# A change to a kernel

A Trainium2 kernel in raw Bass. Each change is traced through the code before it is run; then its result is given, and at the end why.

## The inputs

From the reference program:

~~~python
kernel_name = 'mk_macaron_d2_jaxref_r8_0b451f'
~~~

The reference program's inputs, by name, type and shape:

~~~text
L0_attn_x: float32 [4, 1024, 128]
L0_attn_w_qkv: float32 [384, 128]
L0_attn_b_qkv: float32 [384]
L0_attn_w_proj: float32 [128, 128]
L0_attn_b_proj: float32 [128]
L0_ffn_router_w: float32 [8, 128]
L0_ffn_w_gate: float32 [8, 256, 128]
L0_ffn_w_up: float32 [8, 256, 128]
L0_ffn_w_down: float32 [8, 128, 256]
L1_attn_Wq: float32 [16, 128, 8]
L1_attn_Wk: float32 [16, 128, 8]
L1_attn_Wv: float32 [16, 128, 8]
L1_attn_gn_weight: float32 [128]
L1_attn_gn_bias: float32 [128]
L1_attn_Wout: float32 [128, 128]
L1_ffn_w_gate: float32 [352, 128]
L1_ffn_w_up: float32 [352, 128]
L1_ffn_w_down: float32 [128, 352]
~~~

## The kernel

This version passes the check below. Parts that the changes do not touch are left out, as marked.

~~~python
import concourse.bass as bass
from concourse import mybir
from contextlib import ExitStack
F32 = mybir.dt.float32
F32R = mybir.dt.float32r
BF16 = mybir.dt.bfloat16
I32 = mybir.dt.int32
ALU = mybir.AluOpType
ACT = mybir.ActivationFunctionType
AX = mybir.AxisListType
P = 128
BATCH, SEQ, C = 4, 1024, 128
TOKENS = BATCH * SEQ
TILES = TOKENS // P
GT = 4
GROUPS = TILES // GT
GW = GT * P
# ... lines 18 to 24 left out
BT = SEQ // P
# ... lines 26 to 28 left out
JH = 4
HG = HEADS // JH
AG = BATCH * HG
SLOTS = 3
INNER, FB = 352, 16
NB_C, NB_I = C // FB, INNER // FB
CHUNKS = [(lo, min(P, INNER - lo)) for lo in range(0, INNER, P)]
# ... lines 36 to 47 left out
def macaron(nc, a, out, upto):
    ctx = ExitStack()
    with ctx:
        def sb(name, shape, dt=F32):
            return ctx.enter_context(nc.sbuf_tensor(name, shape, dt))
        x = sb("x", [P, TILES, C])
# ... lines 54 to 63 left out
        def bank(n, count=1):
            return PS[:, n * BANK:(n + count) * BANK]
# ... lines 66 to 69 left out
        wd = sb("wd", [P, EXPERTS * FCH, C])
# ... lines 71 to 75 left out
        xT, V = plane, plane[:, :].rearrange("p (t c) -> p t c", c=C)
# ... lines 77 to 86 left out
        probs = sb("probs", [P, 2, JH, GW])
        wg_raw, wu_raw = (probs[:, k, :, :].rearrange("p j w -> p (j w)") for k in range(2))
        qkf = probs[:, 0, :, :].rearrange("p (u k) w -> p u k w", u=2)
        rest = probs[:, 1, :, :].rearrange("p (u k) w -> p u k w", u=2)
        oT = probs[:, 0, 0:2, :]
        wqkv = sb("wqkv", [P, 3 * C])
        wproj = sb("wproj", [P, C])
        b_qk = sb("b_qk", [P, 2])
        b_v = sb("b_v", [P, C])
        b_proj = sb("b_proj", [P, C])
        ident_b = sb("ident_b", [P, P], BF16)
        qk = sb("qk", [P, SLOTS, 2, JH, SEQ], BF16)
# ... lines 99 to 105 left out
        space = qk[:, :, :, :, :].rearrange("p s k j w -> p (s k j w)").bitcast(F32)
# ... lines 107 to 112 left out
        wdT = sb("wdT", [P, len(CHUNKS), C])
# ... lines 114 to 134 left out
        kconst = probs[:, :, :, :].rearrange("p a j w -> p (a j w)")
        at = [0]
# ... lines 137 to 139 left out
        k_decay, k_row, k_col = const(HEADS * P), const(JH), const(JH * C).rearrange("p (j c) -> p j c", j=JH)
        k_qd, k_kd, k_blk, k_avg, k_g128 = const(P), const(C), const(C), const(C), const(1)
        wret = sb("wret", [P, 3 * C])
        wout = sb("wout", [P, C])
        gn = sb("gn", [P, 2])
        ld = stage_sems(ctx, nc, "ld", "fp4 ret wret x_first x_half x_rest w wd small ident half att ones ident_b whi wlo stored")
        ln = stage_sems(ctx, nc, "ln", "stats link rstd")
        moe = {n: stage_sems(ctx, nc, f"moe{n}", "xn xT_ps xTf xT hi lo logit_ps logits shifted exped gu silu0 silu h y x_acc")
               for n in (0, 2)}
        att = stage_sems(ctx, nc, "att", "xn xT_ps xTf qk_ps qkf_half qkv qkf rest1 part2 parts V to_dram loaded filled read neg_step "
                    "neg_p neg_rows scoredT exped pad Vg pv evac rec on oT_ps oT proj biased added")
        fw = stage_sems(ctx, nc, "fw", "zero q t_ps t")
        ffn = stage_sems(ctx, nc, "ffn", "link t_inv t_over t_exp t_step t_code xq xT_ps xT gu silu0 silu h "
                    "h_inv h_over h_exp h_step h_code hq hT_ps hT y added")
        ret = stage_sems(ctx, nc, "ret", "step xn xT_ps xT proj pj masked vm scoreT decayed state o_ps o update moments "
                    "averaged gvar grstd cn y added")
        dve_step = ctx.enter_context(nc.semaphore("dve_step"))
        split = nc.dram_tensor("split", (2, PARTS, C, TOKENS), BF16, kind="Internal").ap()
# ... lines 158 to 162 left out
        def more(g):
            return not isinstance(g, int) or g + 1 < GROUPS
# ... lines 165 to 179 left out
        def ln_finish(pool, n, g):
            link = Chain(pool, ln["link"])
            link.turn((n * GROUPS + g) * LN_LINKS)
            st = stats[:, bass.ds(g * GT, GT), :]
            tt = pool.tensor_tensor
            pool.wait_ge(ln["stats"], n * GROUPS + g + 1)
            tt(ln_a[:, :], st[:, :, 1], st[:, :, 4], ALU.add)
            tt(ln_b[:, :], st[:, :, 1], st[:, :, 4], ALU.subtract)
            link(tt(ln_c[:, :], st[:, :, 2], st[:, :, 5], ALU.add))
            tt(mean[:, bass.ds(g * GT, GT)], ln_a[:, :], ln_half[:, :], ALU.mult)
# ... lines 190 to 192 left out
            link(tt(ln_c[:, :], ln_c[:, :], ln_eps[:, :], ALU.add))
            link(tt(ln_c[:, :], ln_c[:, :], ln_b[:, :], ALU.add))
            last = tt(rstd[:, bass.ds(g * GT, GT)], ln_c[:, :], neg_half[:, 0:GT], ALU.pow)
            last.then_inc(ln["rstd"], 1)
            pool.wait_ge(ln["rstd"], n * GROUPS + g + 1)
        def normalise(dve, dst, n, g, done):
            t = g * GT
            dve.wait_ge(ln["rstd"], n * GROUPS + g + 1)
            for j in range(GT):
                last = dve.tensor_scalar(dst[:, j * P:(j + 1) * P], x[:, t + j, :], mean[:, bass.ds(t + j, 1)],
                                         rstd[:, bass.ds(t + j, 1)], ALU.subtract, ALU.mult)
            last.then_inc(done, 1)
        def moe_pe(pe, n):
# ... lines 206 to 212 left out
            def logits(g, u):
                if more(g):
# ... lines 215 to 223 left out
            def gate_up(g, e, ready):
                for f in range(FCH):
                    w = slice((e * FCH + f) * P, (e * FCH + f + 1) * P)
                    if ready is not None:
                        pe.wait_ge(s["h"], ready + f)
                    for lhs_hi, lhs_lo, b in ((wg_hi, wg_lo, f), (wu_hi, wu_lo, 2 + f)):
                        hi, lo = (t[:, bass.ds(g % 2 * GW, GW)] for t in (xT_hi, xT_lo))
                        pe.matmul(bank(b), lhs_hi[:, w], hi, start=True, stop=False)
                        pe.matmul(bank(b), lhs_hi[:, w], lo, start=False, stop=False)
                        last = pe.matmul(bank(b), lhs_lo[:, w], hi, start=False, stop=True)
                    last.then_inc(s["gu"], 1)
            def down(g, e):
                q = g * EXPERTS + e
                pe.wait_ge(s["h"], FCH * (q + 1))
                wait(pe, s["x_acc"], q)
                for j in range(GT):
                    for f in range(FCH):
                        last = pe.matmul(bank(4 + e % 2)[:, j * P:(j + 1) * P],
                                         h[:, FCH * (e % 2) + f, j * P:(j + 1) * P],
                                         wd[:, e * FCH + f, :], start=(f == 0), stop=(f == FCH - 1))
                last.then_inc(s["y"], 1)
            def group(g, last_group):
                for e in range(EXPERTS):
                    q = g * EXPERTS + e + 1
                    if e + 1 < EXPERTS:
                        gate_up(g, e + 1, FCH * (q - 1) + 1)
                    elif not last_group:
                        pe.wait_ge(s["lo"], g + 2)
                        gate_up(g + 1, 0, FCH * (q - 1) + 1)
                    down(g, e)
            if n == 0:
                pe.wait_ge(ld["wlo"], 2)
                pe.wait_ge(ld["wd"], 16)
            pe.wait_ge(s["lo"], 1)
            gate_up(0, 0, None)
            group(0, False)
            with pe.Fori(1, GROUPS - 1) as g:
                group(g, False)
            group(GROUPS - 1, True)
        def moe_act(act, n):
            s = moe[n]
            def copy(g, u):
                act.wait_ge(s["xT_ps"], g + 1)
                wait(act, s["logit_ps"], g - 1)
                act.activation(xTf[:, u, :], bank(6 + u), ACT.Copy).then_inc(s["xTf"], 1)
                act.activation(xT[:, bass.ds(g * GW, GW)], bank(6 + u), ACT.Copy).then_inc(s["xT"], 1)
            rolled(act, copy)
            if n == 0:
                act.wait_ge(ld["w"], 32)
                act.activation(wg_hi[:, :], wg_raw, ACT.Copy).then_inc(ld["whi"], 1)
                act.activation(wu_hi[:, :], wu_raw, ACT.Copy).then_inc(ld["whi"], 1)
            for k in range(2):
                act.wait_ge(s["shifted"], k + 1)
                act.activation(rt[3][:, :, :], rt[0][:, :, :], ACT.Exp).then_inc(s["exped"], 1)
            def high(g):
                act.wait_ge(s["xT"], g + 1)
                act.activation(xT_hi[:, bass.ds(g % 2 * GW, GW)], xT[:, bass.ds(g * GW, GW)], ACT.Copy).then_inc(s["hi"], 1)
            def group(g, last_group):
                for e in range(EXPERTS):
                    q = g * EXPERTS + e
                    for f in range(FCH):
                        act.wait_ge(s["gu"], FCH * q + f + 1)
                        wait(act, s["h"], FCH * q)
                        act.activation(sg[:, f, :], bank(f), ACT.Silu).then_inc(s["silu"], 1)
                    if e == 0 and not last_group:
                        high(g + 1)
            high(0)
            act.activation(sg[:, 0, 0:1], xT[:, 0:1], ACT.Silu).then_inc(s["silu0"], 1)
            act.wait_ge(s["silu0"], 1)
            group(0, False)
            with act.Fori(1, GROUPS - 1) as g:
                group(g, False)
            group(GROUPS - 1, True)
        def moe_pool(pool, n):
            s = moe[n]
            if n == 0:
                with pool.Fori(0, GROUPS) as g:
                    ln_finish(pool, 0, g)
                pool.wait_ge(ld["whi"], 2)
                pool.tensor_tensor(wg_lo[:, :], wg_raw, wg_hi[:, :].bitcast(F32), ALU.subtract).then_inc(ld["wlo"], 1)
                pool.tensor_tensor(wu_lo[:, :], wu_raw, wu_hi[:, :].bitcast(F32), ALU.subtract).then_inc(ld["wlo"], 1)
            def low(g):
                pool.wait_ge(s["hi"], g + 1)
                pool.tensor_tensor(xT_lo[:, bass.ds(g % 2 * GW, GW)], xT[:, bass.ds(g * GW, GW)],
# ... lines 308 to 313 stand in the diff
            ln_finish(pool, n + 1, GROUPS - 2)
            ln_finish(pool, n + 1, GROUPS - 1)
        def route(dve, chain, s):
            def b(v):
                return v[:, :].unsqueeze(2).to_broadcast([P, TILES, EXPERTS])
            S, G, T0, T1, T2, T3 = scores, gates, rt[0], rt[1], rt[2], rt[3]
            m, mult, top = rv[0], rv[1], rv[2]
            src = S
            for k in range(2):
                tt = lambda o, i0, i1, op: chain(dve.tensor_tensor(o, i0, i1, op))
                chain(dve.tensor_reduce(m[:, :], src[:, :, :], AX.X, ALU.max))
                chain(dve.tensor_scalar(T2[:, :, :].bitcast(I32), S[:, :, :].bitcast(I32), 0x7FFFFFFF, None, ALU.bitwise_and))
                tt(T2[:, :, :], T2[:, :, :], b(m), ALU.max)
                tt(T3[:, :, :], b(m), S[:, :, :], ALU.subtract)
                chain(dve.scalar_tensor_tensor(T2[:, :, :], T2[:, :, :], JITTER, T3[:, :, :], ALU.mult, ALU.is_ge))
                dve.tensor_tensor(T0[:, :, :], src[:, :, :], b(m), ALU.subtract).then_inc(s["shifted"], 1)
                dve.wait_ge(s["exped"], k + 1)
                tt(T2[:, :, :], T2[:, :, :], T3[:, :, :], ALU.mult)
                chain(dve.tensor_reduce(mult[:, :], T2[:, :, :], AX.X, ALU.add))
                chain(dve.reciprocal(mult[:, :], mult[:, :]))
                tt(T2[:, :, :], src[:, :, :], b(m), ALU.is_equal)
                tt(T2[:, :, :], T2[:, :, :], rank[:, :, :], ALU.mult)
                chain(dve.tensor_reduce(top[:, :], T2[:, :, :], AX.X, ALU.max))
                tt(T2[:, :, :], rank[:, :, :], b(top), ALU.is_equal)
                if k == 0:
                    tt(G[:, :, :], T2[:, :, :], b(mult), ALU.mult)
                    chain(dve.tensor_scalar(T3[:, :, :], T2[:, :, :], -1.0, 1.0, ALU.mult, ALU.add))
                    tt(T3[:, :, :], T3[:, :, :], S[:, :, :], ALU.mult)
                    chain(dve.scalar_tensor_tensor(T1[:, :, :], T2[:, :, :], MASKED, T3[:, :, :], ALU.mult, ALU.add))
                    src = T1
                else:
                    tt(T2[:, :, :], T2[:, :, :], b(mult), ALU.mult)
                    tt(G[:, :, :], G[:, :, :], T2[:, :, :], ALU.add)
                    dve.tensor_scalar(G[:, :, :], G[:, :, :], 0.5, None, ALU.mult).then_inc(s["x_acc"], 1)
        def moe_dve(dve, chain, n, beside=iter(())):
            s = moe[n]
            def tokens(g, u):
                wait(dve, s["xT_ps"], g - 1)
                normalise(dve, xn[:, u, :], n, g, s["xn"])
            def logits(g, u):
                if more(g):
                    tokens(g + 1, 1 - u)
                dve.wait_ge(s["logit_ps"], g + 1)
                dve.tensor_copy(scores[:, bass.ds(g * GT, GT), :],
                                bank(4 + u)[:, 0:GT * EXPERTS].rearrange("p (t e) -> p t e", e=EXPERTS)
                                ).then_inc(s["logits"], 1)
            tokens(0, 0)
            rolled(dve, logits)
            dve.wait_ge(s["logits"], GROUPS)
            route(dve, chain, s)
            dve.wait_ge(s["x_acc"], 1)
            def hidden(q, e):
                for f in range(FCH):
                    dve.wait_ge(s["silu"], FCH * q + f + 1)
                    dve.tensor_tensor(h[:, FCH * (e % 2) + f, :], sg[:, f, :], bank(2 + f), ALU.mult).then_inc(s["h"], 1)
            def add(g, e):
                q = g * EXPERTS + e
                dve.wait_ge(s["y"], q + 1)
                dve.wait_ge(s["x_acc"], q + 1)
                for j in range(GT):
                    t = g * GT + j
                    last = dve.scalar_tensor_tensor(x[:, t, :], bank(4 + e % 2)[:, j * P:(j + 1) * P],
                                                    gates[:, t, e:e + 1], x[:, t, :], ALU.mult, ALU.add)
                last.then_inc(s["x_acc"], 1)
                if e == 0 and later(g, 1):
                    ln_stats(dve, g - 1)
            def group(g, last_group):
                for e in range(EXPERTS):
                    q = g * EXPERTS + e
                    if e + 1 < EXPERTS or not last_group:
                        wait(dve, s["y"], q)
                        hidden(q + 1, (e + 1) % EXPERTS)
                    add(g, e)
                    if isinstance(g, int):
                        next(beside, None)
                        next(beside, None)
            hidden(0, 0)
            group(0, False)
            with dve.Fori(1, GROUPS - 1) as g:
                group(g, False)
# ... lines 394 to 423 left out
        def att_prep_pe(pe):
# ... lines 425 to 431 left out
            def project(g, u):
                if more(g):
# ... lines 434 to 437 left out
                for k in range(2):
                    pe.matmul(bank(2 * k + u), wqkv[:, k * C:(k + 1) * C], xTf[:, u, :], start=True, stop=True
                              ).then_inc(s["qk_ps"], 1)
                for j in range(GT):
                    last = pe.matmul(bank(4 + u)[:, j * P:(j + 1) * P], xTf[:, u, j * P:(j + 1) * P],
                                     wqkv[:, 2 * C:3 * C], start=True, stop=True)
# ... lines 444 to 446 left out
        def att_prep_act(act):
# ... lines 448 to 455 left out
            def turn(g, u):
                if more(g):
                    copy(g + 1, 1 - u)
                wait(act, s["parts"], g - 1)
                for k in range(2):
                    act.wait_ge(s["qk_ps"], 2 * g + k + 1)
                    act.activation(qkf[:, u, k, :], bank(2 * k + u), ACT.Identity, bias=b_qk[:, k:k + 1]).then_inc(s["qkf_half"], 1)
# ... lines 463 to 478 left out
        def att_prep_dve(dve):
# ... lines 480 to 487 left out
            def turn(g, u):
                if more(g):
# ... lines 490 to 493 left out
                dve.tensor_tensor(V[:, bass.ds(g * GT, GT), :], bank(4 + u).rearrange("p (t c) -> p t c", c=C),
                                  b_v[:, :].unsqueeze(1).to_broadcast([P, GT, C]), ALU.add).then_inc(s["V"], 1)
# ... lines 496 to 498 left out
        def att_prep_sp(sp):
            s = att
            def turn(g, u):
                if isinstance(g, int) and g == GROUPS - 2:
                    sp.wait_ge(s["to_dram"], 32 * (SEQ // GW))
                    sp.wait_ge(ld["ones"], 1)
                    att_load(sp, 0)
                sp.wait_ge(s["parts"], g + 1)
                for k in range(2):
                    sp.dma_start(split[k, :, :, bass.ds(g * GW, GW)].rearrange("i c w -> c i w"),
                                 parts[:, u, :, k, :]).then_inc(s["to_dram"], 16)
            rolled(sp, turn)
        def att_load(sp, i):
            slot, b, hg = i % SLOTS, i // HG, i % HG
            for k in range(2):
                for n in range(PARTS * PARTS):
                    part = n // PARTS if k == 0 else n % PARTS
                    src = split[k, part, bass.ds(hg * JH * HD, JH * HD), bass.ds(b * SEQ, SEQ)]
                    sp.dma_start(qk[n * HD:(n + 1) * HD, bass.ds(slot, 1), k, :, :].rearrange("d o j w -> d (o j) w"),
                                 src.rearrange("(j d) w -> d j w", d=HD)).then_inc(att["loaded"], 16)
        LOADS = 2 * PARTS * PARTS * 16
        def att_sp(sp):
            s = att
            sp.wait_ge(s["to_dram"], 32 * GROUPS)
            def turn(i, more):
                sp.wait_ge(s["loaded"], LOADS * (i + 1))
                if more:
# ... lines 526 to 528 left out
                for part in range(PARTS):
                    row = PAIRS + part
                    sp.dma_start(qk[row:row + 1, bass.ds(i % SLOTS, 1), 0, :, :].rearrange("r o j (t w) -> r (o j t) w", w=P),
# ... lines 532 to 537 left out
        def att_pe(pe):
            s = att
            pe.wait_ge(s["V"], GROUPS)
            def score(number, b, group, m):
                j, t, slot = m // BT, m % BT, group % SLOTS
                wait(pe, s["read"], number - 1)
                q = qk[0:PAIRS, bass.ds(slot, 1), 0, j, t * P:(t + 1) * P].rearrange("r o w -> r (o w)")
                for half in range(2):
                    k = qk[0:PAIRS, bass.ds(slot, 1), 1, j, half * GW:(half + 1) * GW].rearrange("r o w -> r (o w)")
                    last = pe.matmul(bank(b + half), q, k, start=True, stop=True)
                last.then_inc(s["filled"], 1)
            def scoreT(r, n, j):
                kt, half, slot = n // 2, n % 2, r % SLOTS
                wait(pe, s["exped"], 64 * r + 4 * n + j - 1)
                k = qk[0:PAIRS + PARTS, bass.ds(slot, 1), 1, j, kt * P:(kt + 1) * P].rearrange("r o w -> r (o w)")
                q = qk[0:PAIRS + PARTS, bass.ds(slot, 1), 0, j, half * GW:(half + 1) * GW].rearrange("r o w -> r (o w)")
                pe.matmul(bank(4 + j % 2), k, q, start=True, stop=True).then_inc(s["scoredT"], 1)
            def values(r, n):
# ... lines 556 to 561 left out
                for j in range(JH):
                    last = pe.matmul(bank(6 + half)[j * 32:(j + 1) * 32, :], Vg[:, kt, j, :], probs[:, half, j, :],
# ... lines 564 to 615 left out
        def att_act(act):
            s = att
            def exps(r, n, heads):
# ... lines 619 to 621 left out
                for j in heads:
                    act.wait_ge(s["scoredT"], 64 * r + 4 * n + j + 1)
                    act.activation(probs[:, half, j, :], bank(4 + j % 2), ACT.Exp, scale=ATT_SCALE).then_inc(s["exped"], 1)
# ... lines 625 to 641 left out
        def att_dve(dve, chain):
# ... lines 643 to 646 left out
            def output(i, turn):
# ... lines 648 to 651 left out
                o = O[:, bass.ds(i // HG * BT, BT), bass.ds(i % HG, 1), :].rearrange("p t o (j d) -> p t (o j) d", d=HD)
                dve.tensor_tensor(o, ot[:, :, :, 0:HD], rec[:, :, :].unsqueeze(3).to_broadcast([P, BT, JH, HD]),
# ... lines 654 to 658 left out
                         (lambda: dve.tensor_copy(neg_p[:, 1, :], neg_r[:, 0, :])))
                for k, step in enumerate(steps):
                    step().then_inc(s["neg_step"], 1)
                    dve.wait_ge(s["neg_step"], 3 * i + k + 1)
                dve.tensor_tensor(neg_p[:, 2, :], neg_r[:, 0, :], neg_p[:, 1, :], ALU.subtract).then_inc(s["neg_p"], 1)
            def rows(i):
                dve.wait_ge(s["filled"], use_number(i, "negT") + 1)
                wait(dve, s["neg_rows"], 48 * i)
                dve.tensor_copy(negT[:, :], bank(use_bank(i, "negT"))[0:PARTS * NS, 0:P // 2].bitcast(BF16)
                                ).then_inc(s["read"], 1)
            def turn(i, first, third):
                for use in USES:
                    if use == "OT":
                        if third:
                            output(i - 2, i)
                    elif use == "negT":
                        if first:
                            rows(i)
                    elif first and (use < NS or not isinstance(i, int) or i + 1 < AG):
                        maximum(use_number(i, use), use_bank(i, use), use % NS)
                        if use == NS - 1:
                            split_max(i)
            for m in range(LEAD_TILES):
                maximum(m, 2 * (m % 2), m)
            turn(0, True, False)
            turn(1, True, False)
            with dve.Fori(2, AG - 1) as i:
                turn(i, True, True)
            turn(AG - 1, True, True)
            turn(AG, False, True)
            dve.wait_ge(s["read"], use_number(AG, "OT") + 1)
            turn(AG + 1, False, True)
        def att_pool(pool):
            s = att
            pool.memset(Vg[:, :, :, HD:2 * HD], 1.0).then_inc(s["pad"], 1)
            pool.memset(Vg[:, :, :, 2 * HD:32], 0.0).then_inc(s["pad"], 1)
            pool.wait_ge(s["pad"], 2)
            pool.wait_ge(s["V"], GROUPS)
            def fill(r):
                wait(pool, s["pv"], STEPS * r)
                src = V[:, bass.ds(r // HG * BT, BT), bass.ds(r % HG * JH * HD, JH * HD)]
                pool.tensor_copy(Vg[:, :, :, 0:HD], src.rearrange("p t (j d) -> p t j d", d=HD)).then_inc(s["Vg"], 1)
            fill(0)
            with pool.Fori(1, AG) as r:
                fill(r)
        def att_proj_pool(pool):
            with pool.Fori(0, GROUPS) as g:
                ln_finish(pool, 2, g)
        def att_proj_pe(pe):
            s = att
            def transposes(g, u):
                pe.wait_ge(s["on"], g + 1)
                wait(pe, s["oT"], g - 1)
                for j in range(GT):
                    last = pe.transpose(bank(6 + u)[:, j * P:(j + 1) * P], xn[:, u, j * P:(j + 1) * P], ident[:, :])
                last.then_inc(s["oT_ps"], 1)
            def project(g, u):
                if more(g):
                    transposes(g + 1, 1 - u)
                pe.wait_ge(s["oT"], g + 1)
                wait(pe, s["added"], g - 1)
                for j in range(GT):
                    last = pe.matmul(bank(4 + u)[:, j * P:(j + 1) * P], oT[:, u, j * P:(j + 1) * P], wproj[:, :],
                                     start=True, stop=True)
                last.then_inc(s["proj"], 1)
            transposes(0, 0)
            rolled(pe, project)
        def att_proj_act(act):
            s = att
            def outputs(g, u):
                act.activation(xn[:, u, :], shared[:, bass.ds(g * GW, GW)], ACT.Copy).then_inc(s["on"], 1)
            def turn(g, u):
                act.wait_ge(s["oT_ps"], g + 1)
                wait(act, s["proj"], g - 1)
                act.activation(oT[:, u, :], bank(6 + u), ACT.Copy).then_inc(s["oT"], 1)
                if not isinstance(g, int) or g + 2 < GROUPS:
                    outputs(g + 2, u)
            act.wait_ge(s["read"], use_number(AG + 1, "OT") + 1)
            outputs(0, 0)
            outputs(1, 1)
# ... lines 739 to 758 stand in the diff
        MAGIC = 1.5 * 2.0 ** 22
        DOWN = 1.0 - 2.0 ** -22
        def fp4(dve, chain, dst, src, amax, scale, t1, t2, nb, last_mul, prescale=1.0):
            def blocks(v):
                return v.rearrange("p (n k) -> p n k", k=FB)
            def wide(v):
                return v.unsqueeze(2).to_broadcast([v.shape[0], nb, FB])
            chain(dve.tensor_reduce(amax, blocks(src), AX.X, ALU.max, apply_absolute_value=True))
            yield
            chain(dve.tensor_scalar(scale, amax, 1.0 / 6.0, 1e-12, ALU.mult, ALU.max))
            yield
            chain(dve.reciprocal(amax, scale))
            yield
            chain(dve.tensor_scalar(amax, amax, DOWN, None, ALU.mult))
            yield
            if prescale != 1.0:
                chain(dve.tensor_scalar(scale, scale, prescale, None, ALU.mult))
                yield
            chain(dve.tensor_tensor(blocks(t1), blocks(src), wide(amax), ALU.mult))
            yield
            chain(dve.tensor_scalar(t2.bitcast(I32), t1.bitcast(I32), 0x7F800000, None, ALU.bitwise_and))
            yield
            chain(dve.tensor_scalar(t2, t2, 1.0, MAGIC, ALU.max, ALU.mult))
            yield
            chain(dve.tensor_tensor(t1, t1, t2, ALU.add))
            yield
            chain(dve.tensor_tensor(t1, t1, t2, ALU.subtract))
            yield
            last_mul(blocks(dst), blocks(t1), wide(scale))
        def fp4_weight_steps(dve, chain):
            dve.wait_ge(ld["fp4"], 48)
            for dst, src, nb, pre in ((wgu_q, wgu_raw, GU_TILES * NB_C, 1.0), (wdn_q, wdn_raw, NB_I, 0.5)):
                n = nb * FB
                yield from fp4(dve, chain, dst, src, amax[:, 0:nb], fscale[:, 0:nb], ft1[:, 0:n], ft2[:, 0:n], nb,
                               lambda o, i0, i1: dve.tensor_tensor(o, i0, i1, ALU.mult).then_inc(fw["q"], 1), pre)
                yield
        def fp4_weights_dve(dve):
            s = fw
            for k in range(2):
                dve.wait_ge(s["t_ps"], k + 1)
                if k == 0:
                    dve.tensor_copy(wguT[:, :], PS[:, 0:2 * INNER]).then_inc(s["t"], 1)
                else:
                    for c, (lo, n) in enumerate(CHUNKS):
                        last = dve.tensor_copy(wdT[0:n, c, :], bank(3)[0:n, c * P:(c + 1) * P])
                    last.then_inc(s["t"], 1)
            dve.wait_ge(s["t"], 2)
        def fp4_weights_pe(pe):
            s = fw
            pe.wait_ge(s["q"], 1)
            for t in range(GU_TILES):
                n = min(P, 2 * INNER - t * P)
                last = pe.transpose(PS[:, t * P:t * P + n], wgu_q[0:n, t * P:(t + 1) * P], ident[0:n, 0:n])
            last.then_inc(s["t_ps"], 1)
            pe.wait_ge(s["q"], 2)
            for c, (lo, n) in enumerate(CHUNKS):
                last = pe.transpose(bank(3)[0:n, c * P:(c + 1) * P], wdn_q[:, lo:lo + n], ident[:, :])
            last.then_inc(s["t_ps"], 1)
        def quantiser(s, pre, src, code, step, amax, scale, dst, nb, done):
            q = {k: s[f"{pre}_{k}"] for k in ("inv", "over", "exp", "step", "code")}
            return {**q, "src": src, "t_code": code, "t_step": step, "amax": amax, "scale": scale, "dst": dst, "nb": nb, "done": done}
        def q_blocks(v):
            return v.rearrange("p (n k) -> p n k", k=FB)
        def q_wide(q, v):
            return v.unsqueeze(2).to_broadcast([P, q["nb"], FB])
        def q_measure(dve, chain, q, r):
            chain(dve.tensor_reduce(q["amax"], q_blocks(q["src"]), AX.X, ALU.max, apply_absolute_value=True))
            wait(dve, q["done"], r)
            chain(dve.tensor_scalar(q["scale"], q["amax"], 1.0 / 6.0, 1e-12, ALU.mult, ALU.max))
            chain(dve.reciprocal(q["amax"], q["scale"]))
            dve.tensor_scalar(q["scale"], q["scale"], -1.0, None, ALU.mult)
            dve.tensor_scalar(q["amax"], q["amax"], DOWN, None, ALU.mult).then_inc(q["inv"], 1)
        def q_over_scale(pool, q, r):
            pool.wait_ge(q["inv"], r + 1)
            pool.tensor_tensor(q_blocks(q["t_code"]), q_blocks(q["src"]), q_wide(q, q["amax"]), ALU.mult).then_inc(q["over"], 1)
        def q_exponent(dve, q, r):
            dve.wait_ge(q["over"], r + 1)
            dve.tensor_scalar(q["t_step"].bitcast(I32), q["t_code"].bitcast(I32), 0x7F800000, None,
                              ALU.bitwise_and).then_inc(q["exp"], 1)
        def q_rounding_step(act, q, r):
            act.wait_ge(q["exp"], r + 1)
            act.activation(q["t_step"], q["t_step"], ACT.Relu, bias=neg_magic[:, 0:1], scale=MAGIC).then_inc(q["step"], 1)
        def q_push(dve, chain, q, r):
            dve.wait_ge(q["step"], r + 1)
            chain(dve.scalar_tensor_tensor(q["t_code"], q["t_step"], MAGIC, q["t_code"], ALU.add, ALU.add))
        def q_pull(dve, q):
            dve.scalar_tensor_tensor(q["t_code"], q["t_step"], MAGIC, q["t_code"], ALU.add, ALU.subtract).then_inc(q["code"], 1)
# ... lines 846 to 861 left out
        def ffn_dve(dve, chain, n):
# ... lines 863 to 866 left out
            def tokens(g):
                wait(dve, s["t_over"], c0 + g)
                for j in range(GT):
                    if j == 0:
                        dve.wait_ge(ln["rstd"], n * GROUPS + g + 1)
                    last = dve.tensor_scalar(fxn[:, j * P:(j + 1) * P], x[:, g * GT + j, :], mean[:, bass.ds(g * GT + j, 1)],
                                             rstd[:, bass.ds(g * GT + j, 1)], ALU.subtract, ALU.mult)
# ... lines 874 to 880 left out
            def add(g):
                dve.wait_ge(s["y"], c0 + g + 1)
                wait(dve, s["added"], c0 + g)
                xs = x[:, bass.ds(g * GT, GT), :].rearrange("p t c -> p (t c)")
                dve.tensor_tensor(xs, bank(7), xs, ALU.add).then_inc(s["added"], 1)
            def turn(g):
                link.turn(T_LINKS + (c0 + g) * (T_LINKS + H_LINKS) - (1 if later(g, 1) else 0))
                if more(g):
# ... lines 889 to 895 left out
                if more(g):
                    q_exponent(dve, tq, c0 + g + 1)
                hidden(g, (2, 3))
                if more(g):
                    q_push(dve, link, tq, c0 + g + 1)
                    q_pull(dve, tq)
                if later(g, 2):
                    add(g - 2)
# ... lines 904 to 914 left out
            add(GROUPS - 2)
            q_push(dve, link, uq, c0 + GROUPS - 1)
            q_pull(dve, uq)
            add(GROUPS - 1)
            dve.wait_ge(s["added"], c0 + GROUPS)
# ... lines 920 to 922 left out
        def ffn_pool(pool, n):
# ... lines 924 to 926 left out
            def turn(g):
                if more(g):
# ... lines 929 to 932 left out
                if more(g):
# ... lines 934 to 946 left out
        def ffn_act(act, n):
# ... lines 948 to 950 left out
            def hiddenT(r, c):
                lo, w = CHUNKS[c]
# ... lines 953 to 964 left out
            def turn(g):
# ... lines 966 to 969 left out
                if more(g):
# ... lines 971 to 973 left out
                if more(g):
# ... lines 975 to 986 left out
        def ffn_pe(pe, n):
            s = ffn
            c0 = done_groups(n)
            def tokens(g):
                pe.wait_ge(s["xq"], c0 + g + 1)
                wait(pe, s["added"], c0 + g - 2)
# ... lines 993 to 1003 left out
            def hiddenT(r, c, tokens_before):
                lo, w = CHUNKS[c]
                pe.wait_ge(s["hq"], c0 + r + 1)
                wait(pe, s["hT"], 3 * (c0 + r) + (-1 if c == 0 else 1))
                if c == 2:
                    wait(pe, s["added"], c0 + r)
                    if tokens_before:
                        pe.wait_ge(s["xT"], c0 + r + 3)
                for j in range(GT):
                    last = pe.transpose(bank(6 + c // 2)[0:w, j * P:(j + 1) * P],
                                        hq[:, j * INNER + lo:j * INNER + lo + w], ident[:, :])
                last.then_inc(s["hT_ps"], 1)
            def down(r):
                pe.wait_ge(s["hT"], 3 * (c0 + r + 1))
                wait(pe, s["added"], c0 + r)
                for j in range(GT):
                    for c, (lo, w) in enumerate(CHUNKS):
# ... lines 1021 to 1023 left out
            def turn(g):
# ... lines 1025 to 1029 left out
                if later(g, 1):
                    hiddenT(g - 1, 0, more(g))
                if more(g):
                    tokens(g + 1)
                if later(g, 1):
                    hiddenT(g - 1, 1, more(g))
                    hiddenT(g - 1, 2, more(g))
# ... lines 1037 to 1054 left out
        def ret_pe(pe):
# ... lines 1056 to 1060 left out
            def project(k, u):
                pe.wait_ge(s["xT"], k + 1)
                o = bank(4 + u)
                pe.matmul(o[:, 0:P], wret[:, 0:C], rxT[:, u, :], start=True, stop=True)
                pe.matmul(o[:, P:2 * P], wret[:, C:2 * C], rxT[:, u, :], start=True, stop=True)
                pe.matmul(o[:, 2 * P:4 * P], rxT[:, u, :], wret[:, C:3 * C], start=True, stop=True).then_inc(s["proj"], 1)
# ... lines 1067 to 1118 left out
        def ret_act(act):
# ... lines 1120 to 1125 left out
            def batch(b, beside, final):
                for c in range(BT):
# ... lines 1128 to 1131 left out
                    act.activation(ro[:, bass.ds(outputs_of(b) + c * P, P)], bank(6)[:, 0:P], ACT.Copy).then_inc(s["o"], 1)
            chunk_in(0, 0)
            batches(act, batch)
        def ret_pool(pool):
# ... lines 1136 to 1139 left out
            def batch(b, beside, final):
                for c in range(BT):
# ... lines 1142 to 1144 left out
                    pool.tensor_tensor(vm[:, u, :, :], vs[:, u, :].unsqueeze(1).to_broadcast([P, JH, C]), k_col,
# ... lines 1146 to 1154 left out
        def ret_dve(dve, chain):
            s = ret
            own = Chain(dve, s["step"])
            def norm(k, u):
                wait(dve, s["xT_ps"], k - 1)
                dve.tensor_scalar(rxn[:, u, :], x[:, k, :], mean[:, bass.ds(k, 1)], rstd[:, bass.ds(k, 1)],
                                  ALU.subtract, ALU.mult).then_inc(s["xn"], 1)
            def masks(k, u):
# ... lines 1163 to 1165 left out
                dve.tensor_tensor(qm[:, u, :, :], o[:, 0:P].unsqueeze(1).to_broadcast([P, JH, P]),
                                  k_row.unsqueeze(2).to_broadcast([P, JH, P]), ALU.mult)
# ... lines 1168 to 1170 left out
            def group_moments(b):
                dve.wait_ge(s["o"], (b + 1) * BT)
                dve.wait_ge(s["o_ps"], (b + 1) * BT)
                for half in range(2):
                    last = dve.bn_stats(rst[:, 2 * half:2 * half + 2, :].rearrange("p a k -> p (a k)"),
                                        ro[:, bass.ds(outputs_of(b) + half * GW, GW)])
                own(last)
                own(dve.tensor_tensor(gm[:, :], rst[:, :, 1], rst[:, :, 1], ALU.mult))
                dve.tensor_reduce(moments[:, 0:1], rst[:, :, 1], AX.X, ALU.add)
                own(dve.scalar_tensor_tensor(gm[:, :], gm[:, :], SEQ / 4.0, rst[:, :, 2], ALU.mult, ALU.add))
                dve.tensor_reduce(moments[:, 1:2], gm[:, :], AX.X, ALU.add).then_inc(s["moments"], 1)
            def group_variance(b):
# ... lines 1183 to 1186 left out
                dve.tensor_scalar(gvar[:, :], gm[:, 1:2], 1.0, LN_EPS, ALU.mult, ALU.add).then_inc(s["gvar"], 1)
            def group_affine(b):
# ... lines 1189 to 1192 left out
                dve.tensor_scalar(cn[:, :], ro[:, bass.ds(outputs_of(b), SEQ)], gm[:, 2:3], gm[:, 3:4],
                                  ALU.mult, ALU.add).then_inc(s["cn"], 1)
            def batch(b, beside, final):
                own.turn(b * STATE_LINKS + ((b - 1) * NORM_LINKS if beside else 0))
                for c in range(BT):
# ... lines 1198 to 1201 left out
                    if beside and c == BT - 1:
                        dve.wait_ge(s["added"], len(Y_CHUNKS) * b)
# ... lines 1204 to 1221 left out
                        group_variance(b - 1)
                    if beside and c in Y_CHUNKS:
                        at = c - Y_CHUNKS[0]
                        if at == 2:
                            dve.wait_ge(s["added"], len(Y_CHUNKS) * (b - 1) + at)
                        xs = x[:, bass.ds((b - 1) * BT + 2 * at, 2), :].rearrange("p t c -> p (t c)")
                        dve.tensor_tensor(xs, bank(7)[:, P:3 * P], xs, ALU.add).then_inc(s["added"], 1)
                        if at == 2:
                            ln_stats(dve, (b - 1) * 2)
                    dve.wait_ge(s["o_ps"], k + 1)
                    dve.scalar_tensor_tensor(state[:, :], state[:, :], k_g128, rtmp[:, :], ALU.mult,
                                             ALU.add).then_inc(s["state"], 1)
                    if beside and c == 2:
                        group_affine(b - 1)
            dve.wait_ge(ln["rstd"], 5 * GROUPS)
            dve.wait_ge(ld["ret"], 32)
            norm(0, 0)
            norm(1, 1)
            masks(0, 0)
            batches(dve, batch)
            b = BATCH - 1
            group_moments(b)
            dve.wait_ge(s["averaged"], 1)
            group_variance(b)
            group_affine(b)
            for half in range(2):
                dve.wait_ge(s["y"], half + 1)
                xs = x[:, bass.ds(b * BT + half * GT, GT), :].rearrange("p t c -> p (t c)")
                dve.tensor_tensor(xs, bank(2 * half), xs, ALU.add).then_inc(s["added"], 1)
            dve.wait_ge(s["added"], RET_ADDED)
            for half in range(2):
                ln_stats(dve, b * 2 + half)
        @block.sync
        def _(sp):
            for name, lo, hi in (("x_first", 0, GT), ("x_half", GT, TILES // 2), ("x_rest", TILES // 2, TILES)):
                sp.dma_start(x[:, lo:hi, :], a["x"][lo * P:hi * P, :].rearrange("(t p) c -> p t c", p=P)).then_inc(ld[name], 16)
            sp.dma_start(ident[:, :], a["ident"]).then_inc(ld["ident"], 16)
            sp.dma_start(wr[:, :], a["router"]).then_inc(ld["small"], 16)
            sp.dma_start(rank[:, :, :], a["rank"]).then_inc(ld["small"], 16)
            sp.dma_start(wg_raw, a["w_gate"]).then_inc(ld["w"], 16)
            sp.dma_start(wu_raw, a["w_up"]).then_inc(ld["w"], 16)
            sp.dma_start(wd[:, :, :], a["w_down"]).then_inc(ld["wd"], 16)
            sp.dma_start(wqkv[:, :], a["w_qkv"]).then_inc(ld["att"], 16)
            sp.dma_start(wproj[:, :], a["w_proj"]).then_inc(ld["att"], 16)
            sp.dma_start(b_qk[:, :], a["b_qk"]).then_inc(ld["att"], 16)
            sp.dma_start(b_v[:, :], a["b_v"]).then_inc(ld["att"], 16)
            sp.dma_start(b_proj[:, :], a["b_proj"]).then_inc(ld["att"], 16)
            done = (moe[0]["x_acc"], E_LAST + 1)
            if upto >= 2:
                att_prep_sp(sp)
                att_sp(sp)
                done = (att["added"], GROUPS)
            if upto >= 3:
                done = (moe[2]["x_acc"], E_LAST + 1)
            if upto >= 4:
                sp.wait_ge(att["added"], GROUPS)
                sp.wait_ge(fw["zero"], 1)
                full = (GU_TILES - 1) * P
                sp.dma_start(wgu_raw[:, 0:full].rearrange("p (t c) -> p t c", c=C),
                             a["w_gu"][0:full, :].rearrange("(t p) c -> p t c", p=P)).then_inc(ld["fp4"], 16)
                sp.dma_start(wgu_raw[0:2 * INNER - full, full:full + C], a["w_gu"][full:2 * INNER, :]).then_inc(ld["fp4"], 16)
                sp.dma_start(wdn_raw, a["w_dn"]).then_inc(ld["fp4"], 16)
                done = (ffn["added"], GROUPS)
            if upto >= 5:
                sp.dma_start(kconst[:, 0:at[0]], a["ret_const"]).then_inc(ld["ret"], 16)
                sp.dma_start(gn[:, :], a["gn"]).then_inc(ld["ret"], 16)
                sp.dma_start(wret[:, :], a["w_ret"]).then_inc(ld["wret"], 16)
                sp.dma_start(wout[:, :], a["w_out"]).then_inc(ld["wret"], 16)
                done = (ret["added"], RET_ADDED)
            if upto >= 6:
                done = (ffn["added"], 2 * GROUPS)
            sp.wait_ge(*done)
            sp.dma_start(out.rearrange("(t p) c -> p t c", p=P), x[:, :, :]).then_inc(ld["stored"], 16)
            sp.wait_ge(ld["stored"], 16)
        @block.gpsimd
        def _(pool):
            pool.memset(neg_half[:, :], -0.5).then_inc(ld["half"], 1)
            pool.memset(neg_magic[:, :], -MAGIC).then_inc(ld["half"], 1)
            for tile, value in ((ln_half, 0.5), (ln_perc, 1.0 / C), (ln_eps, LN_EPS)):
                pool.memset(tile[:, :], value).then_inc(ld["half"], 1)
# ... lines 1302 to 1309 stand in the diff
                att_prep_pool(pool)
                att_pool(pool)
                att_proj_pool(pool)
            if upto >= 3:
                moe_pool(pool, 2)
            if upto >= 4:
                ffn_pool(pool, 3)
            if upto >= 5:
                pool.wait_ge(ld["ret"], 32)
                ret_pool(pool)
            if upto >= 6:
                ffn_pool(pool, 5)
        @block.scalar
        def _(act):
            moe_act(act, 0)
            if upto >= 2:
                act.wait_ge(ld["att"], 80)
                att_prep_act(act)
                att_act(act)
                att_proj_act(act)
            if upto >= 3:
                moe_act(act, 2)
            if upto >= 4:
                ffn_act(act, 3)
            if upto >= 5:
                ret_act(act)
            if upto >= 6:
                ffn_act(act, 5)
        @block.vector
        def _(dve):
            chain = Chain(dve, dve_step)
            dve.wait_ge(ld["x_first"], 16)
            ln_stats(dve, 0)
            for name, first, last in (("x_half", 1, GROUPS // 2), ("x_rest", GROUPS // 2, GROUPS)):
                dve.wait_ge(ld[name], 16)
                with dve.Fori(first, last) as g:
                    ln_stats(dve, g)
            dve.wait_ge(ld["small"], 32)
            moe_dve(dve, chain, 0)
            if upto >= 2:
                att_prep_dve(dve)
                att_dve(dve, chain)
                att_proj_dve(dve)
            if upto >= 3:
                if upto >= 4:
                    dve.memset(wgu_raw[64:P, (GU_TILES - 1) * P:GU_TILES * P], 0.0).then_inc(fw["zero"], 1)
                steps = fp4_weight_steps(dve, chain)
                moe_dve(dve, chain, 2, steps)
                for _ in steps:
                    pass
            if upto >= 4:
                fp4_weights_dve(dve)
                ffn_dve(dve, chain, 3)
            if upto >= 5:
                ret_dve(dve, chain)
            if upto >= 6:
                ffn_dve(dve, chain, 5)
        @block.tensor
        def _(pe):
            pe.wait_ge(ld["ident"], 16)
            pe.wait_ge(ld["small"], 32)
            moe_pe(pe, 0)
            if upto >= 2:
                pe.wait_ge(ld["att"], 80)
                pe.wait_ge(ld["ident_b"], 1)
                att_prep_pe(pe)
                att_pe(pe)
                att_proj_pe(pe)
            if upto >= 3:
                moe_pe(pe, 2)
            if upto >= 4:
                fp4_weights_pe(pe)
                pe.wait_ge(fw["t"], 2)
                ffn_pe(pe, 3)
            if upto >= 5:
                pe.wait_ge(ld["ret"], 32)
                pe.wait_ge(ld["wret"], 32)
                ret_pe(pe)
            if upto >= 6:
                ffn_pe(pe, 5)
def kernel(UPTO=6, **inputs):
# ... lines 1391 to 1397 left out
    arrays = {
        "x": arr("L0_attn_x").reshape(TOKENS, C),
        "router": arr("L0_ffn_router_w").T,
        "w_gate": arr("L0_ffn_w_gate").transpose(2, 0, 1).reshape(C, EXPERTS * FFN),
        "w_up": arr("L0_ffn_w_up").transpose(2, 0, 1).reshape(C, EXPERTS * FFN),
        "w_down": arr("L0_ffn_w_down").transpose(0, 2, 1).reshape(EXPERTS * FCH, P, C).transpose(1, 0, 2),
# ... lines 1404 to 1407 left out
        "b_qk": b_qkv[0:2 * C].reshape(2, C).T,
        "b_v": np.broadcast_to(b_qkv[2 * C:3 * C], (P, C)),
        "b_proj": np.broadcast_to(arr("L0_attn_b_proj"), (P, C)),
# ... lines 1411 to 1416 left out
    same = (head[:, None] == head[None, :]).astype(np.float64)
    arrays["ret_const"] = np.concatenate([
        decay.reshape(P, HEADS * P), own, np.broadcast_to(own.T.reshape(1, JH * C), (P, JH * C)),
# ... lines 1420 to 1424 left out
    arrays["w_ret"] = np.concatenate([arr("L1_attn_" + k).transpose(1, 0, 2).reshape(C, C) for k in ("Wq", "Wk", "Wv")], axis=1)
# ... lines 1426 to 1431 left out
    out = nc.dram_tensor("out", (TOKENS, C), F32, kind="ExternalOutput").ap()
    macaron(nc, args, out, UPTO)
    r = run(nc, [{f"in_{k}": v for k, v in arrays.items()}], core_ids=[0])
    return r.results[0]["out"].reshape(BATCH, SEQ, C)
~~~

## The check

Each version is built for the chip and then run in the instruction-level simulator with its race detector on. The run must end, and the outputs must be finite and agree with the reference within bounds. A version can fail by a data race, a semaphore race, a deadlock, NaN or inf, wrong values, a read of memory that it has not written, or a refusal by the build. The simulator fills memory that was never written with NaN and refuses most reads of bytes that still belong to an earlier tile.

## Change 1, to the kernel above

~~~diff
--- before.py
+++ after.py
@@ -308,6 +308,10 @@
                                    xT_hi[:, bass.ds(g % 2 * GW, GW)].bitcast(F32), ALU.subtract).then_inc(s["lo"], 1)
             low(0)
             low(1)
+            if n == 0:
+                pool.wait_ge(s["lo"], 2)
+                pool.memset(qk[64:P, :, :, :, :].rearrange("p s k j w -> p (s k j w)").bitcast(I32), 0x3F803F80).then_inc(ld["ones"], 1)
+                pool.wait_ge(ld["ones"], 1)
             with pool.Fori(2, GROUPS) as g:
                 ln_finish(pool, n + 1, g - 2)
                 low(g)
@@ -739,20 +743,17 @@
             rolled(act, turn)
         def att_proj_dve(dve):
             s = att
-            def bias(g):
-                xs = x[:, bass.ds(g * GT, GT), :]
-                dve.tensor_tensor(xs, xs, b_proj[:, :].unsqueeze(1).to_broadcast([P, GT, C]), ALU.add).then_inc(s["biased"], 1)
+            biased = probs[:, 1, 0, :]
             def turn(g, u):
-                if more(g):
-                    bias(g + 1)
-                dve.wait_ge(s["biased"], g + 1)
                 dve.wait_ge(s["proj"], g + 1)
                 wait(dve, s["added"], g)
-                xs = x[:, bass.ds(g * GT, GT), :].rearrange("p t c -> p (t c)")
-                dve.tensor_tensor(xs, bank(4 + u), xs, ALU.add).then_inc(s["added"], 1)
+                dve.tensor_tensor(biased.rearrange("p (t c) -> p t c", c=C), bank(4 + u).rearrange("p (t c) -> p t c", c=C),
+                                  b_proj[:, :].unsqueeze(1).to_broadcast([P, GT, C]), ALU.add).then_inc(s["biased"], 1)
                 if later(g, 1):
                     ln_stats(dve, g - 1)
-            bias(0)
+                dve.wait_ge(s["biased"], g + 1)
+                xs = x[:, bass.ds(g * GT, GT), :].rearrange("p t c -> p (t c)")
+                dve.tensor_tensor(xs, biased, xs, ALU.add).then_inc(s["added"], 1)
             rolled(dve, turn)
             dve.wait_ge(s["added"], GROUPS)
             ln_stats(dve, GROUPS - 1)
@@ -1302,8 +1303,6 @@
             pool.wait_ge(ld["half"], 5)
             moe_pool(pool, 0)
             if upto >= 2:
-                pool.memset(qk[64:P, :, :, :, :].rearrange("p s k j w -> p (s k j w)").bitcast(I32), 0x3F803F80).then_inc(ld["ones"], 1)
-                pool.wait_ge(ld["ones"], 1)
                 pool.wait_ge(moe[0]["lo"], GROUPS)
                 pool.wait_ge(ld["ident"], 16)
                 pool.tensor_copy(ident_b[:, :], ident[:, :]).then_inc(ld["ident_b"], 1)
~~~

### Trace

1. The hunks, in order.
 - Hunk 1, `moe_pool`: for `n == 0`, after `low(0)` and `low(1)`, adds a wait `lo >= 2`, a Pool memset of `qk[64:P]` with 0x3F803F80 incrementing `ld["ones"]`, and a wait `ones >= 1`. The `Fori(2, GROUPS)` follows.
 - Hunk 2, `att_proj_dve`: drops `bias(g)`, which added `b_proj` to x in place. Adds `biased = probs[:, 1, 0, :]`, a write of bank(4+u) + b_proj into it with `s["biased"]`, then `ln_stats(g-1)`, the wait `biased >= g+1`, and x += biased with `s["added"]`.
 - Hunk 3, gpsimd block: removes the old memset and its wait, which stood after `moe_pool(pool, 0)` and under `upto >= 2`.

2. Legality of the memset. The instruction is the same as before: partitions 64..127, an I32 view of bf16. `qk` is [P, 3, 2, 4, 1024] bf16, so 24576 elements or 49152 bytes per partition, read as 12288 words. Pool memset to SBUF is a listed Pool operation. `moe_pool` is defined after `qk`, and `ld` exists by then. Nothing is new in operand form, and SBUF does not grow.

3. Counts on `ones`. Only this memset increments it in the printed lines, and it runs once, because `moe_pool(pool, 2)` skips the branch. The value goes 0 to 1. SP waits `ones >= 1` in `att_prep_sp` at g = GROUPS-2 = 6, before `att_load(sp, 0)`. Pool itself waits on it right after. The total is still 1, so no wait can be met by a different increment.

4. Can the added waits block? `lo` gets 1 from `low(0)` and 1 from `low(1)`, both Pool instructions already issued. `low(1)` needs `hi >= 2`, which ScalarE gives in `group(0)` at e = 0 after `silu` for f = 0, 1. Those need `gu >= 1, 2`, which PE gives in `gate_up(0, 0, None)` after `lo >= 1` and `wlo >= 2`. Neither needs `low(2)`. The memset itself waits on nothing else. Afterwards g = 2 runs `ln_finish(1, 0)` and `low(2)`. PE needs `lo >= g + 2` at the end of a group: at g = 0 it needs 2, at g = 1 it needs 3. A late `low(2)` only delays PE. No cycle arises.

5. Does something else use the `qk` bytes during the first MoE? This is the real question, since the old memset followed `ln_finish(pool, 1, GROUPS-1)`, whose `ln["stats"]` wait came after the last MoE add. Now the memset overlaps VectorE `hidden` and `add`, ScalarE `silu`, and PE `gate_up` and `down`. The buffers they touch are `h`, `sg`, `xT_hi`, `xT_lo`, `xT`, `wg_hi/lo`, `wu_hi/lo`, `wd`, `gates`, `x`, `stats`. Printed placements: `x` and `wd` have their own `sb`, `xT` is in `plane`, `wg_raw`/`wu_raw` are in `probs`. The `wg_hi` family is computed only at n == 0 and read again at n == 2, after attention fills `qk`, so it cannot lie in `qk`. The alias `space` of `qk` is made after `qk`, and what is carved from it stands in left-out lines. The declarations of `h`, `sg`, `xT_hi`, `xT_lo` and `rt` are left out as well.

6. Could routing scratch `rt` matter? ScalarE's `high(1)` is not ordered after the end of VectorE's `route`: it follows `exped` 2 and PE's `gu`, whereas `route` still has T2 and G operations. So the memset may run beside the last route operations. This harms only if `rt` shares bytes with `qk`, and no printed line says so. It stays unproved.

7. Do the ones survive until they are read? Between the new place and the old one lie the remaining first-MoE groups; later writers are unchanged. `att_prep` was not ordered after the old memset on ScalarE or VectorE either: `parts` and the others could start before it ended, with only SP waiting on `ones`. Printed writers of `qk` are `att_load` and the row DMAs in `att_sp`. `att_load` waits for `ones` on SP, and later SP DMAs follow that wait in the same queue's issue, so they start after the memset has completed.

8. What left with hunk 3: one wait on `ones` before `moe[0]["lo"] >= GROUPS`, the `ident` wait and the `ident_b` copy. Those two waits remain. `att_pool` writes `Vg`, not `qk`. The `ones` wait already passed earlier on Pool. For `upto < 2` the memset is only extra work.

9. Is `probs[:, 1, 0, :]` free in the projection? `probs` is [P, 2, 4, 512], so the slice is [P, 512]. `oT = probs[:, 0, 0:2, :]` is in the other half. Earlier users are `wu_raw`, `rest`, `exps` writes and PE's `values` reads. VectorE writes `biased` at g = 0 only after `proj >= 1`, incremented by PE's last project matmul. The Trainium skill's TensorE page says matmuls complete in program order, so the `values` reads are over. Those matmuls consumed the exps of ScalarE, and ScalarE entered `att_proj_act` only past the final `read` wait. Old contents are dead.

10. Reuse of the single buffer. At g = 0: write, wait `biased >= 1`, read with `added` 1. At g = 1: `wait(dve, s["added"], g)` stands before the write, so the g = 0 read has completed. A middle trip, g = 4: added >= 4, write, biased >= 5, read. The last, g = 7: added >= 7, biased >= 8, added becomes 8. The same-engine read after write that the skill's VectorE page warns about is held by the `biased` wait.

11. PSUM. VectorE now reads bank(4+u) in the first instruction and not in the one that increments `added`. PE's `project(g)` waits `added` for g-1 groups before writing the bank used at g-2. The read at g-2 completed before `biased >= g-1` passed, hence before `added` reached g-1. While PE fills the other parity's bank, VectorE reads this one. One PSUM input, one SBUF input and fp32 SBUF output is legal.

12. `ln_stats(g-1)` sits between write and wait. It reads x of g-1, complete by `added >= g`. The x rows of group g are touched only by the last operation. The final `wait added >= GROUPS` and `ln_stats(GROUPS-1)` remain.

13. Is `b_proj` loaded? PE waits `ld["att"] >= 80` before everything that leads to `proj`, so VectorE inherits that order; formerly `bias(0)` came without `proj`. Values: (y + b) + x in place of (x + b) + y, an fp32 rounding change only.

14. Next writer of that slice: the SP DMA of `kconst` into `probs`, issued after `added >= GROUPS`. Its last read has then finished.

15. Weighing: every printed wait covers its access, and both counts stay at their old totals. The riskiest new access is the early memset of `qk[64:P]` beside the first MoE. The line that orders its consumers is `sp.wait_ge(ld["ones"], 1)`, while its freedom from aliasing rests on unseen declarations. `biased` is closed by `wait(dve, s["added"], g)`. The forecast is a pass, with a data race as the remaining risk.

Verdict before the run: it passes the check (chance of passing: 77 in 100).

### Result

The version passed the check.

## Why change 1 passed

A near version failed with a data race:

~~~text
RaceCondition: Serialization hazard (Pool instruction with Q7 core 4 writing SBUF partitions 64-79 then Pool instruction with Q7 core 0 writing SBUF partitions 64-79): the earlier instruction is Pool instruction #101 and engine Pool is only synchronized with Pool instructions through #100 when the current instruction issues; two Q7 cores both reading, or both writing, the same 16 SBUF partitions at the same time can corrupt data and hang the Pool engine (seen on trn2 hardware). Make the Pool engine wait for the earlier instruction's completion before it issues the current one.
Earlier instruction:
[cut]
~~~

From that version to this one:

~~~diff
--- before.py
+++ after.py
@@ -310,5 +310,7 @@
             low(1)
             if n == 0:
+                pool.wait_ge(s["lo"], 2)
                 pool.memset(qk[64:P, :, :, :, :].rearrange("p s k j w -> p (s k j w)").bitcast(I32), 0x3F803F80).then_inc(ld["ones"], 1)
+                pool.wait_ge(ld["ones"], 1)
             with pool.Fori(2, GROUPS) as g:
                 ln_finish(pool, n + 1, g - 2)
~~~

The early memset could most easily have broken against its own neighbours on Pool. `low(1)` is a `tensor_tensor` on all partitions from 0, so core 4 writes 64 to 79. The memset starts at partition 64, so core 0 writes 64 to 79. The two write different buffers, but the same 16 partitions through different cores.

`pool.wait_ge(s["lo"], 2)` closes this. Each `low` adds 1, so 2 means that both have completed. The near version lacked the line, and its message reports core 4, then core 0, on 64 to 79, with instruction #101 unsynchronised. #101 is likely `low(1)` and #100 likely `low(0)`: `low(1)` waits for `hi` 2, which follows PE work that waited for `lo` 1.

After the memset, `ln_finish` issues operations from partition 0, the reverse pairing. `pool.wait_ge(ld["ones"], 1)` covers that; no run shows it missing alone. In the older kernel, the `rstd` wait ending `ln_finish(n + 1, GROUPS - 1)` protected the front, and the wait on `ones` the back.

The deciding rule comes from the message. The Trainium skill's GPSIMD page supports its basis: consecutive Pool instructions are no barrier between the Q7 cores.

The trace in hindsight. The forecast was right, but the main risk was missed. Step 4 tested the two added waits only for deadlock, step 3 treated the `ones` wait only as a count and step 8 only as already passed; no step asked what they order between the Q7 cores. Steps 9 to 12 close the `biased` buffer and its banks correctly. Step 7 is false where it says that `parts` could start before the old memset ended with only SP waiting on `ones`: Pool copied `ident_b` after its own wait on `ones`, and PE waits `ld["ident_b"]` before `att_prep_pe`, whose `qk_ps` feeds `qkf` and then `parts`. Its conclusion stands, because the memset now comes earlier still. Steps 5, 6 and 15 rested on left-out declarations for aliasing with `qk`; the pass shows no such conflict in the simulator, and the chip is not run.

To carry over. When a Pool instruction whose operand starts at a partition other than 0 is moved among Pool instructions that start at 0, map each one's cores to partitions and check for a completion wait both before and after it, even if the buffers differ.
